# DLRM tower kernel: full-width evacuation of the pairwise dots, a delayed look-up/fill prologue, two-slot small ids, and a respread last round of layer 1

A Trainium2 kernel in raw Bass, reviewed for correctness before it was run.

## The reference

~~~python
import numpy as np
import jax
import jax.numpy as jnp
def _softmax(x, axis=-1):
    return jax.nn.softmax(x, axis=axis)
def _gelu(x):
    return jax.nn.gelu(x, approximate=True)
def _silu(x):
    return jax.nn.silu(x)
def _sigmoid(x):
    return jax.nn.sigmoid(x)
def _layernorm(x, axis=-1, eps=1e-05):
    m = jnp.mean(x, axis=axis, keepdims=True)
    v = jnp.var(x, axis=axis, keepdims=True)
    return (x - m) / jnp.sqrt(v + eps)
def _scatter_add(tgt, idx, src, axis=0):
    return tgt.at[idx].add(src)
def _segment_sum(src, seg, n):
    return jax.ops.segment_sum(src, seg, n)
kernel_name = 'mk_dlrm_tower_d1_rec_r8_15f584'
def setup_inputs(seed: int=0):
    np.random.seed(seed)
    _w = jnp.asarray
    def _rec_inputs():
        import jax
        import jax.numpy as jnp
        _tk = jax.random.key(seed)
        dense_ctx = jax.random.normal(jax.random.fold_in(_tk, 190), (512, 16), jnp.float32)
        ids = jnp.stack([jax.random.randint(jax.random.fold_in(_tk, 200 + f), (512,), 0, v, jnp.int32) for f, v in enumerate([1000, 12500, 1250, 1250, 1250, 1000, 12500, 12500, 1000, 1000, 1250, 1250, 12500, 1000, 1250, 12500, 12500, 1000, 1250, 1000, 12500, 12500, 1000, 1250, 1250, 1000, 1250, 1000, 1000, 1000, 1000, 1250])], axis=1)
        tbl_0 = 0.05 * jax.random.normal(jax.random.fold_in(_tk, 500 + 0), (1000, 256), jnp.float32)
        tbl_1 = 0.05 * jax.random.normal(jax.random.fold_in(_tk, 500 + 1), (12500, 256), jnp.float32)
        tbl_2 = 0.05 * jax.random.normal(jax.random.fold_in(_tk, 500 + 2), (1250, 256), jnp.float32)
        tbl_3 = 0.05 * jax.random.normal(jax.random.fold_in(_tk, 500 + 3), (1250, 256), jnp.float32)
        tbl_4 = 0.05 * jax.random.normal(jax.random.fold_in(_tk, 500 + 4), (1250, 256), jnp.float32)
        tbl_5 = 0.05 * jax.random.normal(jax.random.fold_in(_tk, 500 + 5), (1000, 256), jnp.float32)
        tbl_6 = 0.05 * jax.random.normal(jax.random.fold_in(_tk, 500 + 6), (12500, 256), jnp.float32)
        tbl_7 = 0.05 * jax.random.normal(jax.random.fold_in(_tk, 500 + 7), (12500, 256), jnp.float32)
        tbl_8 = 0.05 * jax.random.normal(jax.random.fold_in(_tk, 500 + 8), (1000, 256), jnp.float32)
        tbl_9 = 0.05 * jax.random.normal(jax.random.fold_in(_tk, 500 + 9), (1000, 256), jnp.float32)
        tbl_10 = 0.05 * jax.random.normal(jax.random.fold_in(_tk, 500 + 10), (1250, 256), jnp.float32)
        tbl_11 = 0.05 * jax.random.normal(jax.random.fold_in(_tk, 500 + 11), (1250, 256), jnp.float32)
        tbl_12 = 0.05 * jax.random.normal(jax.random.fold_in(_tk, 500 + 12), (12500, 256), jnp.float32)
        tbl_13 = 0.05 * jax.random.normal(jax.random.fold_in(_tk, 500 + 13), (1000, 256), jnp.float32)
        tbl_14 = 0.05 * jax.random.normal(jax.random.fold_in(_tk, 500 + 14), (1250, 256), jnp.float32)
        tbl_15 = 0.05 * jax.random.normal(jax.random.fold_in(_tk, 500 + 15), (12500, 256), jnp.float32)
        tbl_16 = 0.05 * jax.random.normal(jax.random.fold_in(_tk, 500 + 16), (12500, 256), jnp.float32)
        tbl_17 = 0.05 * jax.random.normal(jax.random.fold_in(_tk, 500 + 17), (1000, 256), jnp.float32)
        tbl_18 = 0.05 * jax.random.normal(jax.random.fold_in(_tk, 500 + 18), (1250, 256), jnp.float32)
        tbl_19 = 0.05 * jax.random.normal(jax.random.fold_in(_tk, 500 + 19), (1000, 256), jnp.float32)
        tbl_20 = 0.05 * jax.random.normal(jax.random.fold_in(_tk, 500 + 20), (12500, 256), jnp.float32)
        tbl_21 = 0.05 * jax.random.normal(jax.random.fold_in(_tk, 500 + 21), (12500, 256), jnp.float32)
        tbl_22 = 0.05 * jax.random.normal(jax.random.fold_in(_tk, 500 + 22), (1000, 256), jnp.float32)
        tbl_23 = 0.05 * jax.random.normal(jax.random.fold_in(_tk, 500 + 23), (1250, 256), jnp.float32)
        tbl_24 = 0.05 * jax.random.normal(jax.random.fold_in(_tk, 500 + 24), (1250, 256), jnp.float32)
        tbl_25 = 0.05 * jax.random.normal(jax.random.fold_in(_tk, 500 + 25), (1000, 256), jnp.float32)
        tbl_26 = 0.05 * jax.random.normal(jax.random.fold_in(_tk, 500 + 26), (1250, 256), jnp.float32)
        tbl_27 = 0.05 * jax.random.normal(jax.random.fold_in(_tk, 500 + 27), (1000, 256), jnp.float32)
        tbl_28 = 0.05 * jax.random.normal(jax.random.fold_in(_tk, 500 + 28), (1000, 256), jnp.float32)
        tbl_29 = 0.05 * jax.random.normal(jax.random.fold_in(_tk, 500 + 29), (1000, 256), jnp.float32)
        tbl_30 = 0.05 * jax.random.normal(jax.random.fold_in(_tk, 500 + 30), (1000, 256), jnp.float32)
        tbl_31 = 0.05 * jax.random.normal(jax.random.fold_in(_tk, 500 + 31), (1250, 256), jnp.float32)
        _rk = jax.random.fold_in(_tk, 7)
        W_top1 = 0.0441942 * jax.random.normal(jax.random.fold_in(_tk, 801), (512, 512), jnp.float32)
        W_top2 = 0.0441942 * jax.random.normal(jax.random.fold_in(_tk, 802), (512, 256), jnp.float32)
        W_top3 = 0.0625 * jax.random.normal(jax.random.fold_in(_tk, 803), (256, 1), jnp.float32)
        b_top1 = jnp.zeros((512,), jnp.float32)
        b_top2 = jnp.zeros((256,), jnp.float32)
        return (dense_ctx, ids, tbl_0, tbl_1, tbl_2, tbl_3, tbl_4, tbl_5, tbl_6, tbl_7, tbl_8, tbl_9, tbl_10, tbl_11, tbl_12, tbl_13, tbl_14, tbl_15, tbl_16, tbl_17, tbl_18, tbl_19, tbl_20, tbl_21, tbl_22, tbl_23, tbl_24, tbl_25, tbl_26, tbl_27, tbl_28, tbl_29, tbl_30, tbl_31, W_top1, b_top1, W_top2, b_top2, W_top3)
    dense_ctx, ids, tbl_0, tbl_1, tbl_2, tbl_3, tbl_4, tbl_5, tbl_6, tbl_7, tbl_8, tbl_9, tbl_10, tbl_11, tbl_12, tbl_13, tbl_14, tbl_15, tbl_16, tbl_17, tbl_18, tbl_19, tbl_20, tbl_21, tbl_22, tbl_23, tbl_24, tbl_25, tbl_26, tbl_27, tbl_28, tbl_29, tbl_30, tbl_31, W_top1, b_top1, W_top2, b_top2, W_top3 = _rec_inputs()
    def _L0_rec_setup():
        import jax, jax.numpy as jnp
        import numpy as np
        B, N, D = (1024, 32, 256)
        key = jax.random.key(seed)
        x = jax.random.normal(key, (B, N, D), dtype=jnp.float32)
        return {'x': x}
    _L0_rec_all = _L0_rec_setup()
    _L0_rec_in = {k: v for k, v in _L0_rec_all.items() if k in ()}
    del _L0_rec_all
    return {'dense_ctx': dense_ctx, 'ids': ids, 'tbl_0': tbl_0, 'tbl_1': tbl_1, 'tbl_2': tbl_2, 'tbl_3': tbl_3, 'tbl_4': tbl_4, 'tbl_5': tbl_5, 'tbl_6': tbl_6, 'tbl_7': tbl_7, 'tbl_8': tbl_8, 'tbl_9': tbl_9, 'tbl_10': tbl_10, 'tbl_11': tbl_11, 'tbl_12': tbl_12, 'tbl_13': tbl_13, 'tbl_14': tbl_14, 'tbl_15': tbl_15, 'tbl_16': tbl_16, 'tbl_17': tbl_17, 'tbl_18': tbl_18, 'tbl_19': tbl_19, 'tbl_20': tbl_20, 'tbl_21': tbl_21, 'tbl_22': tbl_22, 'tbl_23': tbl_23, 'tbl_24': tbl_24, 'tbl_25': tbl_25, 'tbl_26': tbl_26, 'tbl_27': tbl_27, 'tbl_28': tbl_28, 'tbl_29': tbl_29, 'tbl_30': tbl_30, 'tbl_31': tbl_31, 'W_top1': W_top1, 'b_top1': b_top1, 'W_top2': W_top2, 'b_top2': b_top2, 'W_top3': W_top3}
def reference(dense_ctx, ids, tbl_0, tbl_1, tbl_2, tbl_3, tbl_4, tbl_5, tbl_6, tbl_7, tbl_8, tbl_9, tbl_10, tbl_11, tbl_12, tbl_13, tbl_14, tbl_15, tbl_16, tbl_17, tbl_18, tbl_19, tbl_20, tbl_21, tbl_22, tbl_23, tbl_24, tbl_25, tbl_26, tbl_27, tbl_28, tbl_29, tbl_30, tbl_31, W_top1, b_top1, W_top2, b_top2, W_top3):
    import jax
    import jax.numpy as jnp
    def _L0_rec_ref(x):
        import jax, jax.numpy as jnp
        import numpy as np
        B, N, D = (1024, 32, 256)
        b, n, d = x.shape
        iu, ju = jnp.triu_indices(n, k=1)
        dots = jnp.einsum('bnd,bmd->bnm', x, x)
        return dots[:, iu, ju]
    e = jnp.stack([tbl_0[ids[:, 0]], tbl_1[ids[:, 1]], tbl_2[ids[:, 2]], tbl_3[ids[:, 3]], tbl_4[ids[:, 4]], tbl_5[ids[:, 5]], tbl_6[ids[:, 6]], tbl_7[ids[:, 7]], tbl_8[ids[:, 8]], tbl_9[ids[:, 9]], tbl_10[ids[:, 10]], tbl_11[ids[:, 11]], tbl_12[ids[:, 12]], tbl_13[ids[:, 13]], tbl_14[ids[:, 14]], tbl_15[ids[:, 15]], tbl_16[ids[:, 16]], tbl_17[ids[:, 17]], tbl_18[ids[:, 18]], tbl_19[ids[:, 19]], tbl_20[ids[:, 20]], tbl_21[ids[:, 21]], tbl_22[ids[:, 22]], tbl_23[ids[:, 23]], tbl_24[ids[:, 24]], tbl_25[ids[:, 25]], tbl_26[ids[:, 26]], tbl_27[ids[:, 27]], tbl_28[ids[:, 28]], tbl_29[ids[:, 29]], tbl_30[ids[:, 30]], tbl_31[ids[:, 31]]], axis=1)
    z = _L0_rec_ref(e)
    z = z.reshape(z.shape[0], -1)
    h = jnp.concatenate([z, dense_ctx], axis=1)
    h = jnp.maximum(h @ W_top1 + b_top1, 0.0)
    h = jnp.maximum(h @ W_top2 + b_top2, 0.0)
    y = h @ W_top3
    return y
_drawn_inputs = setup_inputs
def setup_inputs(seed=0):
    import zlib
    import numpy as np
    out = dict(_drawn_inputs(seed))
    spreads = {'b_top1': (0.0, 0.1), 'b_top2': (0.0, 0.1)}
    factors = {}
    for name, (base, spread) in spreads.items():
        noise = np.random.default_rng([zlib.crc32(name.encode()), seed]).standard_normal(out[name].shape)
        drawn = base * np.exp(spread * noise) if base else spread * noise
        out[name] = jnp.asarray(drawn.astype(out[name].dtype))
    for name, factor in factors.items():
        out[name] = (out[name] * factor).astype(out[name].dtype)
    return out
~~~

## The kernel before

This version passed the check below.

~~~python
from contextlib import ExitStack
import numpy as np
import concourse.bass as bass
from concourse import mybir
F32 = mybir.dt.float32
F32R = mybir.dt.float32r
I32 = mybir.dt.int32
ALU = mybir.AluOpType
ACT = mybir.ActivationFunctionType
P = 128
Q = 32
QUADS = P // Q
N_FIELDS = 32
LOOKED_UP = 4
GROUP = P // N_FIELDS
BATCH = 8
HALF = BATCH // 2
SAMPLES = BATCH * GROUP
BLOCK = 128
BATCHES = BLOCK // SAMPLES
UNIT = 2
PER_GATHER = P // SAMPLES
GATHERS = (N_FIELDS - LOOKED_UP) // PER_GATHER
FILLS = (GATHERS + 1) // 2
SLOTS = BATCHES * GATHERS
JJ = N_FIELDS // QUADS
ACT_SAMPLES = 1
FILL_BANKS = [f % 3 for f in range(15)] + [1]
ROUND = {"layer1": [2, 3, 4, 6, 7, 8, 9, 10], "relu1": 11, "layer2": [13, 14], "relu2": 15, "layer3": 15}
LAST_ROUND = {"layer1": [2, 2, 3, 3, 4, 4, 5, 5], "relu1": 6, "layer2": [], "relu2": None, "layer3": None}
AHEAD = 2
RING = 2 * AHEAD
def build_tower(nc, table, ids, small_tables, small_ids, chunk_rows, dense, w1, w1d, b1, w2, b2, w3, out):
    D = table.shape[1]
    DC = D // P
    B = out.shape[1]
    NB = B // BLOCK
    NM = NB * BATCHES
    H1, H2 = w1.shape[2], w2.shape[2]
    N1, N2 = H1 // P, H2 // P
    KR, CHUNKS = chunk_rows.shape
    assert N_FIELDS == Q and GROUP == QUADS and DC == 2 and CHUNKS % 2 == 0
    TWOS = LOOKED_UP * CHUNKS // 2
    assert FILLS == BATCH // 2 == LOOKED_UP and BATCHES == 2 * UNIT and len(FILL_BANKS) == BATCHES * FILLS == TWOS
    with ExitStack() as ctx:
        def sb(name, shape, dt=F32):
            return ctx.enter_context(nc.sbuf_tensor(name, shape, dt))
        def bank(name):
            return ctx.enter_context(nc.psum_tensor(name, [P, 512], F32))
        def sem(name):
            return ctx.enter_context(nc.semaphore(name))
        ids_sb = sb("ids_sb", [P, 2, NM * GATHERS], I32)
        row_ids = sb("row_ids", [P, NM * GATHERS], I32)
        ident = sb("ident", [P, P])
        small_ids_sb = sb("small_ids_sb", [KR, LOOKED_UP, B], I32)
        chunk_rows_sb = sb("chunk_rows_sb", [KR, CHUNKS])
        small_sb = sb("small_sb", [KR, 2, CHUNKS, D])
        high = sb("high", [KR, RING, D], F32R)
        low = sb("low", [KR, RING, D], F32R)
        one_hot = sb("one_hot", [KR, RING, B], F32R)
        kept = sb("kept", [P, DC, B, LOOKED_UP])
        rows = sb("rows", [P, SLOTS, D])
        xt = sb("xt", [P, BATCHES, DC, 2, SAMPLES, N_FIELDS], F32R)
        squares = sb("squares", [P, 2, UNIT * BATCH, N_FIELDS])
        pairs = sb("pairs", [P, NB, JJ, BLOCK])
        dense_sb = sb("dense_sb", [dense.shape[0], B])
        w1d_sb = sb("w1d_sb", [dense.shape[0], H1])
        w1_sb = sb("w1_sb", [P, JJ, H1])
        w2_sb = sb("w2_sb", [P, N1, H2])
        w3_sb = sb("w3_sb", [P, N2])
        b1_sb = sb("b1_sb", [P, N1])
        b2_sb = sb("b2_sb", [P, N2])
        h1 = sb("h1", [P, N1, BLOCK])
        h2 = sb("h2", [P, N2, BLOCK])
        y = sb("y", [1, B])
        xt_ps = [bank(f"xt_ps{n}") for n in range(3)]
        dots_ps = [ctx.enter_context(nc.psum_tensor(f"dots_ps{n}", [P, HALF, 2, P], F32)) for n in range(2)]
        found_ps = [[dots_ps[n][:, c * 2:(c + 1) * 2, :, :].rearrange("p g h s -> p (g h s)") for c in range(DC)]
                    for n in range(2)]
        mlp_ps = bank("mlp_ps")
        loop_ps = [mlp_ps[:, n * BLOCK:(n + 1) * BLOCK] for n in range(N1)]
        last_l1_ps = [ps[:, 0:BLOCK] for ps in (*xt_ps, mlp_ps)]
        last_l2_ps = [ps[:, 0:BLOCK] for ps in found_ps[0]]
        last_l3_ps = found_ps[1][0][0:1, 0:BLOCK]
        ids_in = sem("ids_in")
        small_in = [[sem(f"small_in{k}_{c}") for c in range(0, CHUNKS, 2)] for k in range(LOOKED_UP)]
        small_ids_in = [sem(f"small_ids_in{k}") for k in range(LOOKED_UP)]
        chunk_rows_in = sem("chunk_rows_in")
        weights_in = sem("weights_in")
        biases_in = sem("biases_in")
        ident_zeroed = sem("ident_zeroed")
        ident_set = sem("ident_set")
        ids_ready = sem("ids_ready")
        high_ready = sem("high_ready")
        low_ready = sem("low_ready")
        one_hot_ready = sem("one_hot_ready")
        chunk_used = sem("chunk_used")
        found_kept = sem("found_kept")
        gathered = [sem(f"gathered{n}") for n in range(SLOTS)]
        transposed = sem("transposed")
        a_ready = sem("a_ready")
        b_ready = sem("b_ready")
        kept_a_ready = sem("kept_a_ready")
        kept_b_ready = sem("kept_b_ready")
        dots_done = sem("dots_done")
        aa_taken = sem("aa_taken")
        dots_taken = sem("dots_taken")
        moved_act = sem("moved_act")
        moved_dve = sem("moved_dve")
        l1_done = sem("l1_done")
        h1_ready = sem("h1_ready")
        l2_done = sem("l2_done")
        h2_ready = sem("h2_ready")
        l3_done = sem("l3_done")
        y_ready = sem("y_ready")
        stored = sem("stored")
        def earlier(b, n, by):
            return (b, n - by) if n >= by else (b - 1, n - by + BATCHES)
        def before_first(b):
            return isinstance(b, int) and b < 0
        def is_first(b):
            return isinstance(b, int) and b == 0
        def xt_fill(n, part, u):
            fields = min(2, GATHERS - 2 * u) * PER_GATHER
            at = 2 * PER_GATHER * u
            return xt[:, n, :, part, :, at:at + fields].rearrange("d c s f -> d c f s"), fields
        def fill_ps(n, u, fields):
            ps = xt_ps[FILL_BANKS[n * FILLS + u]][:]
            return ps.rearrange("d (c f s) -> d c f s", c=DC, s=SAMPLES)[:, :, 0:fields, :]
        def square(n, h, s, product):
            at = (n % UNIT) * BATCH + h * HALF
            return (squares[Q * s:Q * (s + 1), n // UNIT, at:at + HALF, :],
                    dots_ps[h][Q * s:Q * (s + 1), :, product, Q * s:Q * (s + 1)])
        def unit_to_move(b, n, u):
            if u == 0:
                b, n = earlier(b, n, 1)
            return (b if n == 3 else b - 1, 1 - n // 2, (u - 1) % FILLS) if n % UNIT and not before_first(b if n == 3 else b - 1) else None
        def moves(b, unit, of, part, parts):
            todo = []
            for s in (range(ACT_SAMPLES), range(ACT_SAMPLES, GROUP))[of]:
                for q in range(QUADS):
                    col = s * Q + unit * UNIT * BATCH
                    to = pairs[Q * q:Q * (q + 1), b, :, col:col + UNIT * BATCH]
                    todo.append((to, squares[Q * s:Q * (s + 1), unit, :, JJ * q:JJ * (q + 1)].rearrange("i g j -> i j g")))
            return todo[part * len(todo) // parts:(part + 1) * len(todo) // parts]
        block = ctx.enter_context(nc.Block())
        @block.sync
        def _(sp):
            sp.dma_start(ids_sb[:], ids).then_inc(ids_in, 16)
            for k in range(LOOKED_UP):
                if k:
                    sp.dma_start(small_ids_sb[:, k, :],
                                 small_ids[:, k, :].to_broadcast([KR, B])).then_inc(small_ids_in[k], 16)
                if k >= 2:
                    sp.wait_ge(high_ready, (k - 1) * CHUNKS // 2)
                    sp.wait_ge(low_ready, (k - 1) * CHUNKS // 2)
                for c in range(0, CHUNKS, 2):
                    sp.dma_start(small_sb[:, k % 2, c:c + 2, :],
                                 small_tables[k][:, c:c + 2, :]).then_inc(small_in[k][c // 2], 16)
            for to, source in ((b1_sb, b1), (b2_sb, b2), (w3_sb, w3)):
                sp.dma_start(to[:], source).then_inc(biases_in, 16)
            for j in range(JJ):
                sp.dma_start(w1_sb[:, j, :], w1[:, j, :]).then_inc(weights_in, 16)
            sp.dma_start(w1d_sb[:], w1d).then_inc(weights_in, 16)
            sp.dma_start(w2_sb[:], w2).then_inc(weights_in, 16)
            sp.dma_start(dense_sb[:], dense).then_inc(weights_in, 16)
            sp.wait_ge(y_ready, NB)
            sp.dma_start(out, y[:]).then_inc(stored, 16)
            sp.wait_ge(stored, 16)
        @block.gpsimd
        def _(pool):
            nc.gpsimd.memset(ident[:], 0.0).then_inc(ident_zeroed, 1)
            pool.wait_ge(ident_zeroed, 1)
            nc.gpsimd.affine_select(out=ident[:], in_=ident[:], compare_op=ALU.not_equal, fill=1.0, base=0,
                                    pattern=[[-1, P]], channel_multiplier=1).then_inc(ident_set, 1)
            pool.wait_ge(ids_ready, 1)
            for m in range(NM):
                for t in range(GATHERS):
                    slot = m % BATCHES * GATHERS + t
                    if m >= BATCHES and t % 2 == 0:
                        pool.wait_ge(transposed, (m - BATCHES) * FILLS + t // 2 + 1)
                    nc.gpsimd.indirect_dma_start(
                        rows[:, slot, :], None, table,
                        bass.IndirectOffsetOnAxis(ap=row_ids[:, m * GATHERS + t:m * GATHERS + t + 1], axis=0)).then_inc(gathered[slot], 16)
        @block.vector
        def _(dve):
            dve.wait_ge(ids_in, 16)
            nc.vector.tensor_tensor(row_ids[:], ids_sb[:, 0, :], ids_sb[:, 1, :], ALU.add).then_inc(ids_ready, 1)
            def take_b(b, n, u):
                dve.wait_ge(a_ready, b * BATCHES * FILLS + (n * FILLS + u + 1))
                to, fields = xt_fill(n, 1, u)
                nc.vector.tensor_tensor(to, fill_ps(n, u, fields), xt_fill(n, 0, u)[0],
                                        ALU.subtract).then_inc(b_ready, 1)
            def take_kept_b(b, n):
                dve.wait_ge(kept_a_ready, b * BATCHES + (n + 1))
                nc.vector.tensor_tensor(xt[:, n, :, 1, :, N_FIELDS - LOOKED_UP:],
                                        kept[:, :, bass.ds((b * BATCHES + n) * SAMPLES, SAMPLES), :],
                                        xt[:, n, :, 0, :, N_FIELDS - LOOKED_UP:],
                                        ALU.subtract).then_inc(kept_b_ready, 1)
            def take_dots(b, n, h):
                dve.wait_ge(aa_taken, b * BATCHES * 2 + (2 * n + h + 1))
                for s in range(GROUP):
                    to, ab = square(n, h, s, 1)
                    last = nc.vector.tensor_tensor(to, ab, to, ALU.add)
                last.then_inc(dots_taken, 1)
            def move(b, unit, part):
                if part == 0:
                    dve.wait_ge(dots_taken, b * BATCHES * 2 + (unit + 1) * UNIT * 2)
                for to, source in moves(b, unit, 1, part, FILLS):
                    last = nc.vector.tensor_copy(to, source)
                if part == FILLS - 1:
                    last.then_inc(moved_dve, 1)
            def step(b, n):
                for u in range(FILLS):
                    take_b(b, n, u)
                    if u == 0 and not before_first(earlier(b, n, 2)[0]):
                        take_dots(*earlier(b, n, 2), 1)
                    if u == 2:
                        take_dots(*earlier(b, n, 1), 0)
                    if u == 3:
                        take_kept_b(b, n)
                    if unit_to_move(b, n, u):
                        move(*unit_to_move(b, n, u))
            def prepare(two):
                for i in range(2 * two, 2 * two + 2):
                    k, c = divmod(i, CHUNKS)
                    if c == 0:
                        dve.wait_ge(small_ids_in[k], 16)
                    if i >= RING:
                        dve.wait_ge(chunk_used, i - RING + 1)
                    nc.vector.tensor_scalar(one_hot[:, i % RING, :], small_ids_sb[:, k, :], chunk_rows_sb[:, c:c + 1],
                                            None, ALU.is_equal).then_inc(one_hot_ready, 1)
                dve.wait_ge(high_ready, two + 1)
                at = (i - 1) % RING
                nc.vector.tensor_tensor(low[:, at:at + 2, :], small_sb[:, k % 2, c - 1:c + 1, :],
                                        high[:, at:at + 2, :], ALU.subtract).then_inc(low_ready, 1)
            dve.wait_ge(chunk_rows_in, 16)
            for two in range(AHEAD):
                prepare(two)
            for two in range(TWOS):
                take_b(0, *divmod(two, FILLS))
                if two + AHEAD < TWOS:
                    prepare(two + AHEAD)
            for n in range(BATCHES):
                take_kept_b(0, n)
            for h in range(4):
                take_dots(0, h // 2, h % 2)
            for part in range(FILLS - 1):
                move(0, 0, part)
            take_dots(0, 2, 0)
            for n in range(2):
                step(1, n)
            with dve.Fori(1, NB - 1) as b:
                for n in range(2, BATCHES + 2):
                    step(b + n // BATCHES, n % BATCHES)
            step(NB - 1, 2)
            step(NB - 1, 3)
            move(NB - 1, 0, FILLS - 1)
            take_dots(NB - 1, BATCHES - 2, 1)
            take_dots(NB - 1, BATCHES - 1, 0)
            take_dots(NB - 1, BATCHES - 1, 1)
            for part in range(FILLS):
                move(NB - 1, 1, part)
        @block.scalar
        def _(act):
            act.dma_start(small_ids_sb[:, 0, :], small_ids[:, 0, :].to_broadcast([KR, B])).then_inc(small_ids_in[0], 16)
            act.dma_start(chunk_rows_sb[:], chunk_rows).then_inc(chunk_rows_in, 16)
            def keep_found(k):
                act.wait_ge(chunk_used, (k + 1) * CHUNKS)
                for c in range(DC):
                    last = nc.scalar.copy(kept[:, c, :, k], found_ps[k % 2][c])
                last.then_inc(found_kept, 1)
            def take_a(b, n, u):
                act.wait_ge(transposed, b * BATCHES * FILLS + (n * FILLS + u + 1))
                to, fields = xt_fill(n, 0, u)
                nc.scalar.copy(to, fill_ps(n, u, fields)).then_inc(a_ready, 1)
            def take_aa(b, n, h):
                act.wait_ge(dots_done, b * BATCHES * 2 + (2 * n + h + 1))
                if h == 0 and n % UNIT == 0 and not is_first(b):
                    act.wait_ge(moved_dve, 2 * b + (n // UNIT - 1))
                for s in range(GROUP):
                    to, aa = square(n, h, s, 0)
                    last = nc.scalar.mul(to, aa, 0.5)
                last.then_inc(aa_taken, 1)
            def take_kept_a(b, n):
                nc.scalar.copy(xt[:, n, :, 0, :, N_FIELDS - LOOKED_UP:],
                               kept[:, :, bass.ds((b * BATCHES + n) * SAMPLES, SAMPLES), :]
                               ).then_inc(kept_a_ready, 1)
            def move(b, unit, part):
                if part == 1:
                    act.wait_ge(dots_taken, b * BATCHES * 2 + (unit + 1) * UNIT * 2)
                for to, source in moves(b, unit, 0, part - 1, FILLS - 1) if part else ():
                    last = nc.scalar.copy(to, source)
                if part == FILLS - 1:
                    last.then_inc(moved_act, 1)
            def relu1(banks, n):
                nc.scalar.activation(h1[:, n, :], banks[n], ACT.Relu, bias=b1_sb[:, n:n + 1]).then_inc(h1_ready, 1)
            def relu2(b, banks):
                act.wait_ge(l2_done, b + 1)
                for n in range(N2):
                    nc.scalar.activation(h2[:, n, :], banks[n], ACT.Relu, bias=b2_sb[:, n:n + 1]).then_inc(h2_ready, 1)
            def keep_y(b, ps):
                act.wait_ge(l3_done, b + 1)
                nc.scalar.copy(y[:, bass.ds(b * BLOCK, BLOCK)], ps).then_inc(y_ready, 1)
            def prepare(two):
                i = 2 * two
                k, c = divmod(i, CHUNKS)
                if i >= RING:
                    act.wait_ge(chunk_used, i + 2 - RING)
                act.wait_ge(small_in[k][c // 2], 16)
                nc.scalar.copy(high[:, i % RING:i % RING + 2, :],
                               small_sb[:, k % 2, c:c + 2, :]).then_inc(high_ready, 1)
            for two in range(AHEAD):
                prepare(two)
            for two in range(TWOS):
                if two % (CHUNKS // 2) == 0 and two:
                    keep_found(2 * two // CHUNKS - 1)
                take_a(0, *divmod(two, FILLS))
                if two + AHEAD < TWOS:
                    prepare(two + AHEAD)
            keep_found(LOOKED_UP - 1)
            act.wait_ge(found_kept, LOOKED_UP)
            for n in range(BATCHES):
                take_kept_a(0, n)
            act.wait_ge(biases_in, 48)
            def mlp(b, at, schedule):
                if at == schedule["relu1"]:
                    act.wait_ge(l1_done, N1 * (b + 1))
                    for k in range(N1):
                        relu1(loop_ps, k)
                if at == schedule["relu2"]:
                    relu2(b, loop_ps)
                    keep_y(b, loop_ps[0][0:1, :])
            def step(b, n, mlp_block=None, at=0, schedule=None):
                for u in range(FILLS):
                    take_a(b, n, u)
                    if u == 0 and not before_first(earlier(b, n, 2)[0]):
                        take_aa(*earlier(b, n, 2), 1)
                    if u == 2:
                        take_aa(*earlier(b, n, 1), 0)
                    if u == 1:
                        take_kept_a(b, n)
                    if schedule:
                        mlp(mlp_block, at + u, schedule)
                    if unit_to_move(b, n, u):
                        move(*unit_to_move(b, n, u))
            for h in range(4):
                take_aa(0, h // 2, h % 2)
            for part in range(FILLS - 1):
                move(0, 0, part)
            take_aa(0, 2, 0)
            for n in range(2):
                step(1, n)
            with act.Fori(1, NB - 1) as b:
                for n in range(BATCHES):
                    step(b + (n + 2) // BATCHES, (n + 2) % BATCHES, b - 1, n * FILLS, ROUND)
            for n in range(2):
                step(NB - 1, n + 2, NB - 2, n * FILLS, LAST_ROUND)
            move(NB - 1, 0, FILLS - 1)
            take_aa(NB - 1, BATCHES - 2, 1)
            take_aa(NB - 1, BATCHES - 1, 0)
            take_aa(NB - 1, BATCHES - 1, 1)
            for part in range(FILLS):
                move(NB - 1, 1, part)
            relu2(NB - 2, loop_ps)
            keep_y(NB - 2, loop_ps[0][0:1, :])
            for k in range(N1):
                act.wait_ge(l1_done, (NB - 1) * N1 + k + 1)
                relu1(last_l1_ps, k)
            relu2(NB - 1, last_l2_ps)
            keep_y(NB - 1, last_l3_ps)
        @block.tensor
        def _(pe):
            def look_up(two):
                for i in range(2 * two, 2 * two + 2):
                    k, c = divmod(i, CHUNKS)
                    if c == 0 and k >= 2:
                        pe.wait_ge(found_kept, k - 1)
                    pe.wait_ge(one_hot_ready, i + 1)
                    if i % 2 == 0:
                        pe.wait_ge(high_ready, two + 1)
                        pe.wait_ge(low_ready, two + 1)
                    for part in (high, low):
                        for d in range(DC):
                            last = nc.tensor.matmul(
                                found_ps[k % 2][d], part[:, i % RING, d * P:(d + 1) * P], one_hot[:, i % RING, :],
                                start=(c == 0 and part is high), stop=(c == CHUNKS - 1 and part is low))
                    last.then_inc(chunk_used, 1)
            def fill(b, n, u):
                at_fill = n * FILLS + u
                ps = xt_ps[FILL_BANKS[at_fill]]
                if not (is_first(b) and at_fill < 3):
                    last_use = max(f - (f >= at_fill) * len(FILL_BANKS) for f in range(len(FILL_BANKS))
                                   if FILL_BANKS[f] == FILL_BANKS[at_fill])
                    pe.wait_ge(b_ready, b * BATCHES * FILLS + (last_use + 1))
                for t in range(2 * u, min(2 * u + 2, GATHERS)):
                    slot = n * GATHERS + t
                    pe.wait_ge(gathered[slot], 16 * (b + 1))
                    for c in range(DC):
                        at = (2 * c + t % 2) * P
                        last = nc.tensor.transpose(ps[:, at:at + P],
                                                   rows[:, slot, c * P:(c + 1) * P], ident[:])
                last.then_inc(transposed, 1)
            def dots(b, n, u):
                h = u // 2
                if u == 0:
                    pe.wait_ge(b_ready, b * BATCHES * FILLS + (n + 1) * FILLS)
                    pe.wait_ge(kept_b_ready, b * BATCHES + (n + 1))
                if u % 2 == 0 and not (is_first(b) and n == 0):
                    pe.wait_ge(dots_taken, b * BATCHES * 2 + (2 * n + h - 1))
                for g in range(2 * u, 2 * u + 2):
                    for c in range(DC):
                        x = xt[:, n, c, :, g * GROUP:(g + 1) * GROUP, :].rearrange("d h s f -> d h (s f)")
                        last = nc.tensor.matmul(dots_ps[h][:, g % HALF, :, :], x[:, 0, :], x,
                                                start=(c == 0), stop=(c == DC - 1))
                if u % 2 == 1:
                    last.then_inc(dots_done, 1)
            def layer1(b, n, half, banks):
                for j in range(half * JJ // 2, (half + 1) * JJ // 2):
                    nc.tensor.matmul(banks[n], w1_sb[:, j, n * P:(n + 1) * P], pairs[:, b, j, :],
                                     start=(j == 0), stop=False)
                if half:
                    nc.tensor.matmul(banks[n], w1d_sb[:, n * P:(n + 1) * P], dense_sb[:, bass.ds(b * BLOCK, BLOCK)],
                                     start=False, stop=True).then_inc(l1_done, 1)
            def layer2(n, k, banks):
                done = nc.tensor.matmul(banks[n], w2_sb[:, k, n * P:(n + 1) * P], h1[:, k, :],
                                        start=(k == 0), stop=(k == N1 - 1))
                if n == N2 - 1 and k == N1 - 1:
                    done.then_inc(l2_done, 1)
            def pairs_complete(b):
                pe.wait_ge(moved_dve, 2 * (b + 1))
                pe.wait_ge(moved_act, 2 * (b + 1))
            def layer3(b, ps):
                for k in range(N2):
                    pe.wait_ge(h2_ready, N2 * b + (k + 1))
                    last = nc.tensor.matmul(ps, w3_sb[:, k:k + 1], h2[:, k, :], start=(k == 0), stop=(k == N2 - 1))
                last.then_inc(l3_done, 1)
            def mlp(b, at, schedule):
                for i, when in enumerate(schedule["layer1"]):
                    if at == when:
                        if i == 0:
                            pairs_complete(b)
                            pe.wait_ge(a_ready, ((b + 1) * BATCHES + 2) * FILLS + 1)
                        layer1(b, i // 2, i % 2, loop_ps)
                for i, when in enumerate(schedule["layer2"]):
                    if at == when:
                        if i == 0:
                            pe.wait_ge(h1_ready, N1 * (b + 1))
                        for k in range(N1):
                            layer2(i, k, loop_ps)
                if at == schedule["layer3"]:
                    pe.wait_ge(h2_ready, N2 * (b + 1))
                    layer3(b, loop_ps[0][0:1, :])
            def step(b, n, mlp_block=None, at=0, schedule=None):
                for u in range(FILLS):
                    fill(b, n, u)
                    if u:
                        dots(*earlier(b, n, 1), u - 1)
                    elif not before_first(earlier(b, n, 2)[0]):
                        dots(*earlier(b, n, 2), FILLS - 1)
                    if schedule:
                        mlp(mlp_block, at + u, schedule)
            pe.wait_ge(ident_set, 1)
            for two in range(TWOS):
                look_up(two)
                fill(0, *divmod(two, FILLS))
            pe.wait_ge(found_kept, LOOKED_UP)
            for two in range(3 * FILLS - 1):
                dots(0, *divmod(two, FILLS))
            for n in range(2):
                step(1, n)
            pe.wait_ge(weights_in, 16 * (JJ + 3))
            with pe.Fori(1, NB - 1) as b:
                for n in range(BATCHES):
                    step(b + (n + 2) // BATCHES, (n + 2) % BATCHES, b - 1, n * FILLS, ROUND)
            for n in range(2):
                step(NB - 1, n + 2, NB - 2, n * FILLS, LAST_ROUND)
            dots(NB - 1, BATCHES - 2, FILLS - 1)
            for u in range(FILLS):
                dots(NB - 1, BATCHES - 1, u)
            pe.wait_ge(h1_ready, N1 * (NB - 1))
            for n in range(N2):
                for k in range(N1):
                    layer2(n, k, loop_ps)
            pe.wait_ge(h2_ready, N2 * (NB - 1))
            layer3(NB - 2, loop_ps[0][0:1, :])
            pairs_complete(NB - 1)
            for k in range(N1 + 1):
                if k < N1:
                    if last_l1_ps[k] is last_l1_ps[-1]:
                        pe.wait_ge(y_ready, NB - 1)
                    for half in range(2):
                        layer1(NB - 1, k, half, last_l1_ps)
                if k:
                    pe.wait_ge(h1_ready, (NB - 1) * N1 + k)
                    for n in range(N2):
                        layer2(n, k - 1, last_l2_ps)
            layer3(NB - 1, last_l3_ps)
def kernel(**inputs):
    import concourse.bacc as bacc
    from concourse.bass_utils import run_bass_kernel_spmd
    a = {k: np.asarray(v) for k, v in inputs.items()}
    ids, dense = a["ids"], a["dense_ctx"]
    B, F = ids.shape
    nb, nm = B // BLOCK, B // SAMPLES
    tables = [a[f"tbl_{f}"] for f in range(F)]
    by_size = sorted(range(F), key=lambda f: -tables[f].shape[0])
    order = sorted(by_size[:F - LOOKED_UP]) + sorted(by_size[F - LOOKED_UP:])
    gathered, looked_up = order[:F - LOOKED_UP], order[F - LOOKED_UP:]
    samples = np.arange(B).reshape(nb, GROUP, B // nb // GROUP).transpose(0, 2, 1).reshape(nm, SAMPLES)
    ids_m = ids[samples]
    per_gather = ids_m[:, :, gathered].reshape(nm, SAMPLES, GATHERS, PER_GATHER).transpose(3, 1, 0, 2)
    first_row = np.cumsum([0] + [tables[f].shape[0] for f in gathered[:-1]]).astype(np.int32)
    base = np.repeat(first_row.reshape(GATHERS, PER_GATHER).T, SAMPLES, axis=0)
    chunks = 8
    n_rows = tables[looked_up[0]].shape[0]
    kr = n_rows // chunks
    assert kr <= P and kr * chunks == n_rows and all(tables[f].shape[0] == n_rows for f in looked_up)
    W1 = a["W_top1"]
    H1 = W1.shape[1]
    row_of = np.zeros((F, F), np.int64)
    iu, ju = np.triu_indices(F, k=1)
    row_of[iu, ju] = row_of[ju, iu] = np.arange(len(iu))
    i, j = np.nonzero(1 - np.eye(F, dtype=np.int64))
    w1 = np.zeros((QUADS, Q, JJ, H1), W1.dtype)
    w1[j // JJ, i, j % JJ] = W1[row_of[np.array(order)[i], np.array(order)[j]]]
    arrays = {
        "table": np.concatenate([tables[f] for f in gathered], axis=0),
        "ids": np.stack([per_gather.reshape(P, -1), np.tile(base, (1, nm))], axis=1),
        "small_tables": np.stack([tables[f].reshape(kr, chunks, -1) for f in looked_up]),
        "small_ids": ids_m[:, :, looked_up].reshape(B, LOOKED_UP).T[None],
        "chunk_rows": np.arange(n_rows, dtype=np.float32).reshape(kr, chunks),
        "dense": dense.T,
        "w1": w1.reshape(P, JJ, H1),
        "w1d": W1[len(iu):],
        "b1": a["b_top1"].reshape(-1, P).T,
        "w2": a["W_top2"].reshape(H1 // P, P, -1).transpose(1, 0, 2),
        "b2": a["b_top2"].reshape(-1, P).T,
        "w3": a["W_top3"].reshape(-1, P).T,
    }
    arrays = {k: np.ascontiguousarray(v) for k, v in arrays.items()}
    nc = bacc.Bacc("TRN2", target_bir_lowering=False, num_devices=1)
    args = [nc.dram_tensor(k, v.shape, mybir.dt.from_np(v.dtype), kind="ExternalInput").ap() for k, v in arrays.items()]
    args.append(nc.dram_tensor("out", (1, B), F32, kind="ExternalOutput").ap())
    build_tower(nc, *args)
    got = run_bass_kernel_spmd(nc, [arrays], core_ids=[0]).results[0]["out"]
    return got.reshape(B, 1)
~~~

## The change

The change replaces four per-quadrant evacuations of each half of the dot products with one 128-partition ScalarE multiply and one VectorE add into a wider `summed` buffer, and picks the diagonal blocks out only in `moves`. The space for that buffer comes partly from double-buffering `small_ids_sb`. In the prologue, fills trail the one-hot look-ups by `LAG` steps, and block 1's first fills are interleaved with block 0's dots. In the last round, layer 1 is spread over more steps and its relu is placed after the steps.

~~~diff
--- before.py
+++ after.py
@@ -26,10 +26,11 @@
 JJ = N_FIELDS // QUADS
 ACT_SAMPLES = 1
 FILL_BANKS = [f % 3 for f in range(15)] + [1]
 ROUND = {"layer1": [2, 3, 4, 6, 7, 8, 9, 10], "relu1": 11, "layer2": [13, 14], "relu2": 15, "layer3": 15}
-LAST_ROUND = {"layer1": [2, 2, 3, 3, 4, 4, 5, 5], "relu1": 6, "layer2": [], "relu2": None, "layer3": None}
+LAST_ROUND = {"layer1": [1, 2, 3, 4, 5, 6, 7, 7], "relu1": None, "layer2": [], "relu2": None, "layer3": None}
 AHEAD = 2
+LAG = 2
 RING = 2 * AHEAD
 def build_tower(nc, table, ids, small_tables, small_ids, chunk_rows, dense, w1, w1d, b1, w2, b2, w3, out):
     D = table.shape[1]
     DC = D // P
@@ -51,18 +52,18 @@
             return ctx.enter_context(nc.semaphore(name))
         ids_sb = sb("ids_sb", [P, 2, NM * GATHERS], I32)
         row_ids = sb("row_ids", [P, NM * GATHERS], I32)
         ident = sb("ident", [P, P])
-        small_ids_sb = sb("small_ids_sb", [KR, LOOKED_UP, B], I32)
+        small_ids_sb = sb("small_ids_sb", [KR, 2, B], I32)
         chunk_rows_sb = sb("chunk_rows_sb", [KR, CHUNKS])
         small_sb = sb("small_sb", [KR, 2, CHUNKS, D])
         high = sb("high", [KR, RING, D], F32R)
         low = sb("low", [KR, RING, D], F32R)
         one_hot = sb("one_hot", [KR, RING, B], F32R)
         kept = sb("kept", [P, DC, B, LOOKED_UP])
         rows = sb("rows", [P, SLOTS, D])
         xt = sb("xt", [P, BATCHES, DC, 2, SAMPLES, N_FIELDS], F32R)
-        squares = sb("squares", [P, 2, UNIT * BATCH, N_FIELDS])
+        summed = sb("summed", [P, 2, UNIT * BATCH, P])
         pairs = sb("pairs", [P, NB, JJ, BLOCK])
         dense_sb = sb("dense_sb", [dense.shape[0], B])
         w1d_sb = sb("w1d_sb", [dense.shape[0], H1])
         w1_sb = sb("w1_sb", [P, JJ, H1])
@@ -126,12 +127,11 @@
             return xt[:, n, :, part, :, at:at + fields].rearrange("d c s f -> d c f s"), fields
         def fill_ps(n, u, fields):
             ps = xt_ps[FILL_BANKS[n * FILLS + u]][:]
             return ps.rearrange("d (c f s) -> d c f s", c=DC, s=SAMPLES)[:, :, 0:fields, :]
-        def square(n, h, s, product):
+        def half(n, h, product):
             at = (n % UNIT) * BATCH + h * HALF
-            return (squares[Q * s:Q * (s + 1), n // UNIT, at:at + HALF, :],
-                    dots_ps[h][Q * s:Q * (s + 1), :, product, Q * s:Q * (s + 1)])
+            return summed[:, n // UNIT, at:at + HALF, :], dots_ps[h][:, :, product, :]
         def unit_to_move(b, n, u):
             if u == 0:
                 b, n = earlier(b, n, 1)
             return (b if n == 3 else b - 1, 1 - n // 2, (u - 1) % FILLS) if n % UNIT and not before_first(b if n == 3 else b - 1) else None
@@ -140,21 +140,23 @@
             for s in (range(ACT_SAMPLES), range(ACT_SAMPLES, GROUP))[of]:
                 for q in range(QUADS):
                     col = s * Q + unit * UNIT * BATCH
                     to = pairs[Q * q:Q * (q + 1), b, :, col:col + UNIT * BATCH]
-                    todo.append((to, squares[Q * s:Q * (s + 1), unit, :, JJ * q:JJ * (q + 1)].rearrange("i g j -> i j g")))
+                    square = summed[Q * s:Q * (s + 1), unit, :, Q * s + JJ * q:Q * s + JJ * (q + 1)]
+                    todo.append((to, square.rearrange("i g j -> i j g")))
             return todo[part * len(todo) // parts:(part + 1) * len(todo) // parts]
         block = ctx.enter_context(nc.Block())
         @block.sync
         def _(sp):
             sp.dma_start(ids_sb[:], ids).then_inc(ids_in, 16)
             for k in range(LOOKED_UP):
-                if k:
-                    sp.dma_start(small_ids_sb[:, k, :],
-                                 small_ids[:, k, :].to_broadcast([KR, B])).then_inc(small_ids_in[k], 16)
                 if k >= 2:
+                    sp.wait_ge(one_hot_ready, (k - 1) * CHUNKS)
                     sp.wait_ge(high_ready, (k - 1) * CHUNKS // 2)
                     sp.wait_ge(low_ready, (k - 1) * CHUNKS // 2)
+                if k:
+                    sp.dma_start(small_ids_sb[:, k % 2, :],
+                                 small_ids[:, k, :].to_broadcast([KR, B])).then_inc(small_ids_in[k], 16)
                 for c in range(0, CHUNKS, 2):
                     sp.dma_start(small_sb[:, k % 2, c:c + 2, :],
                                  small_tables[k][:, c:c + 2, :]).then_inc(small_in[k][c // 2], 16)
             for to, source in ((b1_sb, b1), (b2_sb, b2), (w3_sb, w3)):
@@ -198,12 +200,10 @@
                                         xt[:, n, :, 0, :, N_FIELDS - LOOKED_UP:],
                                         ALU.subtract).then_inc(kept_b_ready, 1)
             def take_dots(b, n, h):
                 dve.wait_ge(aa_taken, b * BATCHES * 2 + (2 * n + h + 1))
-                for s in range(GROUP):
-                    to, ab = square(n, h, s, 1)
-                    last = nc.vector.tensor_tensor(to, ab, to, ALU.add)
-                last.then_inc(dots_taken, 1)
+                to, ab = half(n, h, 1)
+                nc.vector.tensor_tensor(to, ab, to, ALU.add).then_inc(dots_taken, 1)
             def move(b, unit, part):
                 if part == 0:
                     dve.wait_ge(dots_taken, b * BATCHES * 2 + (unit + 1) * UNIT * 2)
                 for to, source in moves(b, unit, 1, part, FILLS):
@@ -227,30 +227,37 @@
                     if c == 0:
                         dve.wait_ge(small_ids_in[k], 16)
                     if i >= RING:
                         dve.wait_ge(chunk_used, i - RING + 1)
-                    nc.vector.tensor_scalar(one_hot[:, i % RING, :], small_ids_sb[:, k, :], chunk_rows_sb[:, c:c + 1],
+                    nc.vector.tensor_scalar(one_hot[:, i % RING, :], small_ids_sb[:, k % 2, :], chunk_rows_sb[:, c:c + 1],
                                             None, ALU.is_equal).then_inc(one_hot_ready, 1)
                 dve.wait_ge(high_ready, two + 1)
                 at = (i - 1) % RING
                 nc.vector.tensor_tensor(low[:, at:at + 2, :], small_sb[:, k % 2, c - 1:c + 1, :],
                                         high[:, at:at + 2, :], ALU.subtract).then_inc(low_ready, 1)
             dve.wait_ge(chunk_rows_in, 16)
             for two in range(AHEAD):
                 prepare(two)
-            for two in range(TWOS):
-                take_b(0, *divmod(two, FILLS))
+            for two in range(TWOS + LAG):
                 if two + AHEAD < TWOS:
                     prepare(two + AHEAD)
-            for n in range(BATCHES):
+                if two == TWOS:
+                    take_kept_b(0, 0)
+                if two >= LAG:
+                    take_b(0, *divmod(two - LAG, FILLS))
+            for n in range(1, BATCHES):
                 take_kept_b(0, n)
-            for h in range(4):
-                take_dots(0, h // 2, h % 2)
-            for part in range(FILLS - 1):
-                move(0, 0, part)
-            take_dots(0, 2, 0)
-            for n in range(2):
-                step(1, n)
+            take_dots(0, 0, 0)
+            take_dots(0, 0, 1)
+            for u in range(FILLS):
+                take_b(1, 0, u)
+                take_dots(0, 1 + u // 2, u % 2)
+                if u:
+                    move(0, 0, u - 1)
+            take_kept_b(1, 0)
+            take_dots(0, 3, 0)
+            move(0, 0, FILLS - 1)
+            step(1, 1)
             with dve.Fori(1, NB - 1) as b:
                 for n in range(2, BATCHES + 2):
                     step(b + n // BATCHES, n % BATCHES)
             step(NB - 1, 2)
@@ -277,12 +284,10 @@
             def take_aa(b, n, h):
                 act.wait_ge(dots_done, b * BATCHES * 2 + (2 * n + h + 1))
                 if h == 0 and n % UNIT == 0 and not is_first(b):
                     act.wait_ge(moved_dve, 2 * b + (n // UNIT - 1))
-                for s in range(GROUP):
-                    to, aa = square(n, h, s, 0)
-                    last = nc.scalar.mul(to, aa, 0.5)
-                last.then_inc(aa_taken, 1)
+                to, aa = half(n, h, 0)
+                nc.scalar.mul(to, aa, 0.5).then_inc(aa_taken, 1)
             def take_kept_a(b, n):
                 nc.scalar.copy(xt[:, n, :, 0, :, N_FIELDS - LOOKED_UP:],
                                kept[:, :, bass.ds((b * BATCHES + n) * SAMPLES, SAMPLES), :]
                                ).then_inc(kept_a_ready, 1)
@@ -311,24 +316,28 @@
                 nc.scalar.copy(high[:, i % RING:i % RING + 2, :],
                                small_sb[:, k % 2, c:c + 2, :]).then_inc(high_ready, 1)
             for two in range(AHEAD):
                 prepare(two)
-            for two in range(TWOS):
+            for two in range(TWOS + LAG):
                 if two % (CHUNKS // 2) == 0 and two:
                     keep_found(2 * two // CHUNKS - 1)
-                take_a(0, *divmod(two, FILLS))
+                if two == TWOS:
+                    act.wait_ge(found_kept, LOOKED_UP)
+                    take_kept_a(0, 0)
                 if two + AHEAD < TWOS:
                     prepare(two + AHEAD)
-            keep_found(LOOKED_UP - 1)
-            act.wait_ge(found_kept, LOOKED_UP)
-            for n in range(BATCHES):
+                if two >= LAG:
+                    take_a(0, *divmod(two - LAG, FILLS))
+            for n in range(1, BATCHES):
                 take_kept_a(0, n)
             act.wait_ge(biases_in, 48)
+            def relu1_all(b):
+                act.wait_ge(l1_done, N1 * (b + 1))
+                for k in range(N1):
+                    relu1(loop_ps, k)
             def mlp(b, at, schedule):
                 if at == schedule["relu1"]:
-                    act.wait_ge(l1_done, N1 * (b + 1))
-                    for k in range(N1):
-                        relu1(loop_ps, k)
+                    relu1_all(b)
                 if at == schedule["relu2"]:
                     relu2(b, loop_ps)
                     keep_y(b, loop_ps[0][0:1, :])
             def step(b, n, mlp_block=None, at=0, schedule=None):
@@ -343,22 +352,27 @@
                     if schedule:
                         mlp(mlp_block, at + u, schedule)
                     if unit_to_move(b, n, u):
                         move(*unit_to_move(b, n, u))
-            for h in range(4):
-                take_aa(0, h // 2, h % 2)
-            for part in range(FILLS - 1):
-                move(0, 0, part)
-            take_aa(0, 2, 0)
-            for n in range(2):
-                step(1, n)
+            take_aa(0, 0, 0)
+            take_aa(0, 0, 1)
+            for u in range(FILLS):
+                take_a(1, 0, u)
+                take_aa(0, 1 + u // 2, u % 2)
+                if u:
+                    move(0, 0, u - 1)
+            take_kept_a(1, 0)
+            take_aa(0, 3, 0)
+            move(0, 0, FILLS - 1)
+            step(1, 1)
             with act.Fori(1, NB - 1) as b:
                 for n in range(BATCHES):
                     step(b + (n + 2) // BATCHES, (n + 2) % BATCHES, b - 1, n * FILLS, ROUND)
             for n in range(2):
                 step(NB - 1, n + 2, NB - 2, n * FILLS, LAST_ROUND)
             move(NB - 1, 0, FILLS - 1)
             take_aa(NB - 1, BATCHES - 2, 1)
+            relu1_all(NB - 2)
             take_aa(NB - 1, BATCHES - 1, 0)
             take_aa(NB - 1, BATCHES - 1, 1)
             for part in range(FILLS):
                 move(NB - 1, 1, part)
@@ -460,16 +474,23 @@
                         dots(*earlier(b, n, 2), FILLS - 1)
                     if schedule:
                         mlp(mlp_block, at + u, schedule)
             pe.wait_ge(ident_set, 1)
-            for two in range(TWOS):
-                look_up(two)
-                fill(0, *divmod(two, FILLS))
+            for two in range(TWOS + LAG):
+                if two < TWOS:
+                    look_up(two)
+                if two >= LAG:
+                    fill(0, *divmod(two - LAG, FILLS))
             pe.wait_ge(found_kept, LOOKED_UP)
-            for two in range(3 * FILLS - 1):
-                dots(0, *divmod(two, FILLS))
-            for n in range(2):
-                step(1, n)
+            for u in range(FILLS):
+                dots(0, 0, u)
+            for u in range(FILLS):
+                fill(1, 0, u)
+                dots(0, 1 + u // 2, 2 * (u % 2))
+                dots(0, 1 + u // 2, 2 * (u % 2) + 1)
+            for u in range(FILLS - 1):
+                dots(0, 3, u)
+            step(1, 1)
             pe.wait_ge(weights_in, 16 * (JJ + 3))
             with pe.Fori(1, NB - 1) as b:
                 for n in range(BATCHES):
                     step(b + (n + 2) // BATCHES, (n + 2) % BATCHES, b - 1, n * FILLS, ROUND)
~~~

## The check

The check is the build for the chip, then a run in the instruction-level simulator with its race detector on. The run must end, and the outputs must be finite and agree with the reference within bounds. The ways it can end:

A. it passes
B. a data race: two accesses to the same memory (SBUF, PSUM or DRAM) that nothing orders, a PSUM bank conflict among them
C. a semaphore race: a wait that different increments can meet, or an increment or clear that is not ordered with a wait and can change what the wait sees
D. deadlock or hang: instructions wait on each other for ever, whether the build finds the cycle, the simulator stops, or the run times out
E. NaN or inf turns up in an output or on the way
F. wrong values: finite, but they differ from the reference by more than the check allows
G. a read of memory that was never written or still holds another tile's data, or an access out of bounds
H. the build refuses the kernel: no space, an operand or instruction that the hardware rules do not allow, or a check of the builder such as low-precision accumulation
I. the chip stops the program with an error

## The review, before the run

Constants: 16 look-up steps (`TWOS`), 4 fills per batch, 4 batches per block, NB = 4, KR = 125.

**SBUF space.** This is the tightest number. `squares` was 4096 B per partition and `summed` is 2·16·128·4 = 16384 B. `small_ids_sb` falls from 8192 to 4096 B. Adding every tensor gives about 211,840 B, or 211,904 B with 32-byte padding. The Trainium skill's SBUF page leaves about 208 KiB = 212,992 B on trn2 after the descriptor scratch. It fits with about 1 KB spare; four id slots would not have fitted.

**`small_ids_sb` reuse.** Slot `k % 2` is rewritten for k = 2 after `sp.wait_ge(one_hot_ready, (k - 1) * CHUNKS)` = 8, so all eight one-hots of k = 0 have read it. For k = 3 the wait is 16. ScalarE's own DMA into slot 0 is ordered through `small_ids_in[0]` and then `one_hot_ready`. VectorE needs k = 2 at `prepare(8)`, in trip 6; its release comes from `prepare(3)`, in trip 1. There is no cycle.

**Lagged prologue.** PE trip t runs `look_up(t)` and then fill t−2.
- `prepare(t+2)` needs `chunk_used` ≥ 2t+2, which is `look_up(t)`. Before that, PE needs `take_b` of fills about six behind.
- `keep_found` falls at trips 4, 8, 12 and 16, so all four are made. PE's waits at steps 8 and 12 want counts 1 and 2, given at trips 4 and 8.
- Fill 15 (bank 1) wants `b_ready` ≥ 14, from VectorE trip 15, before VectorE blocks on `take_kept_b(0, 0)`.
- `take_kept_a(0, 0)` follows the wait for `found_kept` = 4. PE repeats that wait before dots overwrite the aliased `found_ps` banks.

**Block 0/1 hand-over.**
- PE runs dots(0,0,·), then fill(1,0,u) with two dots each, through (0,2,3). It continues with (0,3,0..2), and `step(1, 1)` starts with dots(0,3,3).
- ScalarE and VectorE take halves (0,0,0) to (0,3,0) in that order, and the step continues with (0,3,1).
- The waits on `dots_taken` are 1 to 6 for dots(0,1,0) to (0,3,2), each already met by an earlier take.
- fill(1,0,3) wants `b_ready` ≥ 17, given by `take_b(1, 0, 0)`.
- Overwriting `xt[:, 0]` is ordered by `transposed` ≥ 17, which PE raises after dots(0,0,·).
- All four parts of `move(0, 0, ·)` are issued once. VectorE's part 0 needs `dots_taken` = 4, reached at u = 1 just before it. ScalarE's part 1 waits for the same count at u = 2.

**`summed`.** The dots matmul writes all 128 partitions × 256 columns per group, so the wider reads see written, finite data. Offset `Q * s + JJ * q` on partitions `Q * s` selects the same diagonal blocks as before. Reuse is guarded by `moved_dve` ≥ 2b−1 or 2b; ScalarE's own moves precede in order. ScalarE's read, VectorE's read and PE's rewrite of a dots bank are serialised by `aa_taken` and `dots_taken`. The add has one PSUM input.

**Last round.** Layer 1 now starts at step 1. `pairs_complete(2)` wants 6; the sixth move is part 3 in `step(3, 2)` u = 0, whose dots (3,0,3) PE issued at u = 0. `a_ready` ≥ 57 is ScalarE's first copy of that step and follows `keep_y(1)`, so `mlp_ps` is free. The accumulation groups in that bank run one after another. `relu1_all(2)` wants `l1_done` = 12, issued at step 7. PE then needs `dots_taken` 29 and 30 for (3,3,·), neither dependent on the relu. `h1_ready` = 12 precedes layer 2's overwrite of `loop_ps`.

**Names and numerics.** `half` as a function is shadowed only inside tensor-engine code that does not call it. The arithmetic is unchanged.

The least trusted place is the SBUF margin, followed by the hand-written block 0/1 interleave.

A 0.89, B 0.03, C 0.01, D 0.02, E 0.005, F 0.015, G 0.01, H 0.015, I 0.005.

Forecast: A.

## The result

The version failed with a data race.

~~~text
RaceCondition: Single-core race (core 0)
WRITE(summed) without proper synchronization with prior op READ(summed) which is Activation instruction #61, but this WRITE is only synchronized with Activation instructions through #60.
Prior Instruction I-1221 : ACT TensorCopy out=[dt.float32@pairs_set+262144:[[4096, 32], [128, 8], [1, 16]]] in=[dt.float32@summed_set+16:[[4096, 32], [1, 8], [128, 16]]] 
Current Instruction I-1234 : ACT Activation wait:S[moved_dve]>=1 out=[dt.float32@summed_set:[[4096, 128], [1, 512]]] in=[dt.float32@dots_ps0_set:[[1024, 128], [256, 4], [1, 128]], 0, 0.5, 0] func=ActivationFunctionType.Identity  update:S[aa_taken]++1
~~~

## The repair

A later version passed the same check. Against the failing version:

~~~diff
--- before.py
+++ after.py
@@ -285,6 +285,7 @@
                 act.wait_ge(dots_done, b * BATCHES * 2 + (2 * n + h + 1))
                 if h == 0 and n % UNIT == 0 and not is_first(b):
                     act.wait_ge(moved_dve, 2 * b + (n // UNIT - 1))
+                    act.wait_ge(moved_act, 2 * b + (n // UNIT - 1))
                 to, aa = half(n, h, 0)
                 nc.scalar.mul(to, aa, 0.5).then_inc(aa_taken, 1)
             def take_kept_a(b, n):
~~~

## Why

The fault is a write-after-read on ScalarE alone, made by the new hand-written interleave of blocks 0 and 1. These ScalarE lines cause it:

`take_kept_a(1, 0)`
`take_aa(0, 3, 0)`
`move(0, 0, FILLS - 1)`
`step(1, 1)`

**The two instructions.** The prior one reads `summed_set+16` on 32 partitions and writes `pairs_set+262144`. Offset 16 is `JJ * q` with q = 2, and 262144 is 64 rows of 4096, so the output starts at partition 64, block 0. ScalarE's four copies for unit 0 are split over parts 1 to 3 as one, one and two. The q = 2 copy therefore belongs to part 3, which is `move(0, 0, FILLS - 1)`. The later instruction writes `summed` from offset 0 on 128 partitions and waits for `moved_dve` ≥ 1. In `take_aa`, 2b + (n // UNIT − 1) = 1 gives b = 1, n = 0, with h = 0. That is the call in `step(1, 1)` at u = 2.

**What orders the write.** Two chains reach it:
- It waits for `dots_done` ≥ 9. PE gives this after dots(1,0,0) and dots(1,0,1), which waited for `dots_taken` ≥ 7. VectorE's seventh take is (0,3,0), which waited for `aa_taken` ≥ 7, the increment of `take_aa(0, 3, 0)`.
- `moved_dve` ≥ 1 comes from VectorE's `move(0, 0, FILLS - 1)`, and the last ScalarE count VectorE had waited for there is the same `aa_taken` ≥ 7.

PE's other waits up to that point reach no further than `take_a(1, 0, 3)` and `take_kept_a(1, 0)`, which come earlier still.

So everything through `take_aa(0, 3, 0)` is known to be complete, and nothing after it. The move now follows it directly. Counting ScalarE's two DMA starts and then its compute instructions makes `take_aa(0, 3, 0)` number 60 and the q = 2 copy number 61, exactly the tool's figures. The q = 3 copy, number 62, carries `moved_act`, and no wait of ScalarE looked at that semaphore.

**Why the earlier version passed.** There `step(1, 0)` ran on ScalarE, and `unit_to_move(1, 0, 0)` gives (0, 0, 3). The last part thus ran at u = 0, before `take_aa(0, 3, 0)` at u = 2. The same chain through `aa_taken` ≥ 7 happened to cover it. The loop keeps that order for both units: part 3 always precedes the `take_aa` that the chain vouches for.

**The repair.** Its one added line, `act.wait_ge(moved_act, 2 * b + (n // UNIT - 1))`, makes the write wait for ScalarE's own last copy of the unit being replaced. For b = 1, n = 0 it asks for 1, which the q = 3 copy supplies. That copy is ahead in ScalarE's code, so the wait cannot block for ever. It is a real ordering on the reader's completion, so it cures the fault. By the count above it is needed only at this first reuse; in later rounds it repeats an order that already holds.

The wider `summed`, the two id slots, `LAG` and `LAST_ROUND` have nothing to do with the race. The old per-quadrant write overlapped the copy's read too. The repaired version differs by that line alone and passes, so nothing else in the change fails this check. Putting the move back before `take_aa(0, 3, 0)` should also restore the cover (not run).

## On a chip

Nothing shown says that it does harm on a chip: the skill's PSUM page calls ScalarE's queue strict FIFO, and the code puts six ScalarE instructions between the read and the write. The skill's VectorE page measures stale same-engine reads after writes, which one intervening VectorE instruction removed, but no page measures a write after a read on ScalarE, so the order is unproved there rather than shown to break.

## The review in hindsight

The wrong step is "Reuse is guarded by `moved_dve` ≥ 2b−1 or 2b; ScalarE's own moves precede in order." It took program order on one engine as enough and followed no semaphore back to ScalarE. The kernel itself does not rely on that for these reads after writes: `act.wait_ge(found_kept, LOOKED_UP)` makes ScalarE wait on its own increments before it reads `kept`, and GpSimd does the same with `ident_zeroed`.

"All four parts of `move(0, 0, ·)` are issued once" was true, but that item checked the calls and the counts they wait for without asking what part 3's new place left unordered. Asking which ScalarE instruction `dots_done` ≥ 9 and `moved_dve` ≥ 1 vouch for gives `take_aa(0, 3, 0)`. Reading the next line, `move(0, 0, FILLS - 1)`, then shows the copy left outside.

The review did name the block 0/1 interleave among its least trusted places, second after SBUF space. It worked that part out for counts, deadlock and the overwrite of `xt[:, 0]`, but not for the overwrite of `summed`, and gave B 0.03.

## What to carry to other kernels

When instructions are reordered on one engine, check again every buffer that this engine both reads and later overwrites: program order did not satisfy the race detector here. For each overwrite, follow its waits back through the other engines to the last instruction of its own engine that they vouch for, and see that the reader stands at or before it. An order that holds only through such a chain can vanish when two neighbouring calls change places. A wait on the reader's own completion count states the order outright; here the version with that wait passed the check.
